# A change to a kernel

A Trainium2 kernel in Tile. Each change is traced through the code before it is run; then its result is given, and at the end why.

## The inputs

From the reference program:

~~~python
kernel_name = 'mk_adaln_attn_ffn_d1_seqx_r4_54a91e'
~~~

The reference program's inputs, by name, type and shape:

~~~text
x: float32 [32, 256, 256]
cond_1024: float32 [32, 256]
L0_cond_W1: float32 [256, 256]
L0_cond_b1: float32 [256]
L0_cond_W2: float32 [256, 256]
L0_cond_b2: float32 [256]
L0_attn_Wq: float32 [256, 256]
L0_attn_Wk: float32 [256, 256]
L0_attn_Wv: float32 [256, 256]
L0_attn_Wo: float32 [256, 256]
L0_cond2_base_layer: float32 [256, 256]
L0_cond2_w1: float32 [256, 256]
L0_cond2_b1: float32 [256]
L0_cond2_w2: float32 [256, 4096]
L0_cond2_b2: float32 [4096]
L0_cond2_ln_g: float32 [256]
L0_cond2_ln_b: float32 [256]
L0_ffn_ln1_weight: float32 [256]
L0_ffn_ln1_bias: float32 [256]
L0_ffn_ln2_weight: float32 [256]
L0_ffn_ln2_bias: float32 [256]
L0_ffn_qkv_weight: float32 [384, 256]
L0_ffn_proj_weight: float32 [256, 256]
L0_ffn_router_weight: float32 [256, 8]
L0_ffn_moe_w1: float32 [8, 256, 512]
L0_ffn_moe_w2: float32 [8, 512, 256]
~~~

## The kernel

This version passes the check below. Parts that the changes do not touch are left out, as marked.

~~~python
import math
from contextlib import ExitStack
import concourse.bass as bass
import concourse.tile as tile
from concourse import mybir
from concourse.masks import make_identity
from concourse._compat import with_exitstack
F32 = mybir.dt.float32
I32 = mybir.dt.int32
BF16 = mybir.dt.bfloat16
AF = mybir.ActivationFunctionType
ALU = mybir.AluOpType
AX = mybir.AxisListType
PSUM = bass.MemoryType.PSUM
DRAM = bass.MemoryType.DRAM
P = 128
S = 32
T = 256
D = 256
RANK = 8
NKV, QPK, HD = 4, 4, 16
NE, FF = 8, 512
NTOK = S * T
NJ = NTOK // P
NSG = NJ // 4
CAP = int(math.ceil(NTOK * 2 / NE * 1.25))
BLK = 256
SURE = CAP // T
PACK = NJ // 4
NR = 3 * 4 * SURE
EARLYB = 11
NB = 2 * NTOK // BLK + NE - 1 + EARLYB - 8
PLANS = (54, 62, NB)
AHEAD = 20
HALF = 2.3
EARLY = 3
IDBASE = 96 * 128
DR = D + NE
X1, X2, RS, NM, WX = 0, DR, 2 * DR, 2 * DR + 1, 2 * DR + 2
NEG = -3.0e38
EPS = 1e-5
@with_exitstack
def block_kernel(ctx: ExitStack, tc: tile.TileContext, a: dict, out: bass.AP):
    nc = tc.nc
    const = ctx.enter_context(tc.tile_pool(name="const", bufs=1))
    dram = ctx.enter_context(tc.tile_pool(name="dram", bufs=1, space=DRAM))
    xx_d = dram.tile([T, S, WX], F32, name="xx_d")
    z2_d = dram.tile([NTOK, D], F32, name="z2_d")
    res_d = dram.tile([NSG, P, 4 * D], F32, name="res_d")
    y_d = dram.tile([NB * BLK, D], F32, name="y_d")
    ident = const.tile([P, P], F32, name="ident")
    make_identity(nc, ident)
    neghalf = const.tile([P, 4], F32, name="neghalf")
    nc.vector.memset(neghalf, -0.5)
    ones_f = const.tile([P, P], F32, name="ones_f")
    nc.vector.memset(ones_f, 1.0)
    rwp = const.tile([P, 2, NE], F32, name="rwp")
    wp2 = const.tile([P, 2, DR], F32, name="wp2")
    rsum_wb = const.tile([P, 2, NE], F32, name="rsum_wb")
    def load(pool, name, shape, src, eng=None):
        t = pool.tile(shape, F32, name=name)
        (eng or nc.sync).dma_start(out=t, in_=src)
        return t
    def rstd_of(pool, mv, n, parts=P):
        ve = pool.tile([P, n], F32, name="ve")
        nc.gpsimd.tensor_scalar(ve[:parts], mv[:parts, :, 1], EPS, None, ALU.add)
        rs = pool.tile([P, n], F32, name="rs")
        nc.gpsimd.tensor_tensor(rs[:parts], ve[:parts], neghalf[:parts, :n], ALU.pow)
        return rs
    def stats(pool, mv, i, src, parts=P):
        st = pool.tile([P, nc.vector.BN_STATS_DIM], F32, name="st")
        nc.vector.bn_stats(st[:parts], src)
        nc.vector.bn_aggr(mv[:parts, i, :], st[:parts])
    xxp = ctx.enter_context(tc.tile_pool(name="xxp", bufs=EARLY))
    live2 = [{} for _ in range(NSG)]
    def fetch_steps(sg, lo, hi):
        src = xx_d[16 * sg : 16 * sg + 16].rearrange("(j b) s e -> b s j e", j=4)
        for b in range(4):
            nc.sync.dma_start(
                out=live2[sg]["xx"][32 * b + lo : 32 * b + hi], in_=src[b, lo:hi]
            )
    with ExitStack() as c1:
        k1 = c1.enter_context(tc.tile_pool(name="k1", bufs=1))
        w1 = c1.enter_context(tc.tile_pool(name="w1", bufs=2))
        pa = c1.enter_context(tc.tile_pool(name="pa", bufs=2, space=PSUM))
        live = [{} for _ in range(S)]
        def halves(name, src):
            return load(k1, name, [P, 2, src.shape[1]], src.rearrange("(c p) o -> p c o", p=P))
        def load_x(s):
            v = live[s]
            v["xt"] = w1.tile([P, 2, T], F32, name="xt", bufs=4)
            nc.sync.dma_start(out=v["xt"], in_=a["x_t"][s].rearrange("(c p) t -> p c t", p=P))
            v["xs"] = w1.tile([P, 2, D], F32, name="xs", bufs=6)
            nc.sync.dma_start(out=v["xs"], in_=a["x"][s].rearrange("(c p) d -> p c d", p=P))
        cond = load(k1, "cond", [S, D], a["cond"])
        w1t = halves("w1t", a["cond_w1t"])
        vec = load(k1, "vec", [P, 2, 5], a["vec"])
        w2t = halves("w2t", a["cond_w2t"])
        wq, wk = halves("wq", a["wq"]), halves("wk", a["wk"])
        load_x(0)
        wv, wot = halves("wv", a["wv"]), halves("wot", a["wot"])
        load_x(1)
        c2w1 = halves("c2w1", a["c2_w1"])
        c2b2 = load(k1, "c2b2", [P, 2, 2, RANK], a["c2_b2"])
        c2w2 = k1.tile([P, 2, 2, RANK * D], F32, name="c2w2")
        for f in range(2):
            nc.sync.dma_start(
                out=c2w2[:, :, f, :],
                in_=a["c2_w2"].rearrange("(c p) (f o) -> p c f o", p=P, f=2)[:, :, f, :],
            )
            if f == 0:
                load_x(2)
        rw = halves("rw", a["rw"])
        ln = load(const, "ln", [P, 2, 4], a["ln"])
        base_t = halves("base_t", a["base_t"])
        base = k1.tile([P, 2, DR], F32, name="base")
        nc.sync.dma_start(
            out=base[:, :, :D], in_=a["base"].rearrange("(c p) o -> p c o", p=P)
        )
        nc.sync.dma_start(out=wp2[:, :, :D], in_=a["wp2"])
        wp2t = load(k1, "wp2t", [P, 2, 2, P], a["wp2t"].rearrange("(c p) g k -> p c g k", p=P))
        cb1, cb2, c2b1, lng, lnb = (vec[:, :, i] for i in range(5))
        gate1 = k1.tile([P, 2, S], F32, name="gate1")
        ab = k1.tile([P, 2, 2, S, 2, 32], F32, name="ab")
        nc.gpsimd.memset(ab, 0.0)
        m_qk = k1.tile([P, 2, D], F32, name="m_qk")
        w_vo = k1.tile([P, 2, D], F32, name="w_vo")
        cmask = k1.tile([P, 3, P], F32, name="cmask")
        nc.gpsimd.memset(cmask, 0.0)
        for blk in (0, 2):
            nc.gpsimd.affine_select(
                out=cmask[:, blk, :], in_=cmask[:, blk, :], compare_op=ALU.is_ge,
                fill=NEG, base=0, pattern=[[-1, P]], channel_multiplier=1,
            )
        def dense(w, src):
            ps = pa.tile([P, 2, S], F32, name="ps_d", tag="b")
            for m in range(2):
                for c in range(2):
                    nc.tensor.matmul(
                        ps[:, m, :], lhsT=w[:, c, m * P : (m + 1) * P], rhs=src[:, c, :],
                        start=(c == 0), stop=(c == 1),
                    )
            return ps
        def turned(src):
            ps = pa.tile([P, 2, S], F32, name="ps_c", tag="d")
            for c in range(2):
                nc.tensor.transpose(ps[:, c, :], src[:, c * P : (c + 1) * P], ident[:S, :S])
            return ps
        def gates():
            cond_t = k1.tile([P, 2, S], F32, name="cond_t")
            nc.vector.tensor_copy(cond_t, turned(cond))
            ps = dense(w1t, cond_t)
            pre = k1.tile([P, 2, S], F32, name="pre")
            sg = k1.tile([P, 2, S], F32, name="sg")
# ... lines 155 to 159 left out
            hid = k1.tile([P, 2, S], F32, name="hid")
# ... lines 161 to 167 left out
        def folded(dst, lhs, rhs, scale):
            ps = pa.tile([P, 2, D], F32, name="ps_w", tag="c")
            for m in range(2):
                for c in range(2):
                    nc.tensor.matmul(
                        ps[:, m, :], lhsT=lhs[:, c, m * P : (m + 1) * P], rhs=rhs[:, c, :],
                        start=(c == 0), stop=(c == 1),
                    )
            nc.vector.tensor_scalar(dst, ps, scale, None, ALU.mult)
        def condition():
            mv = k1.tile([P, 1, 2], F32, name="mv")
            stats(k1, mv, 0, cond, S)
            rs = rstd_of(k1, mv, 1, S)
            zc = k1.tile([S, D], F32, name="zc")
# ... lines 182 to 185 left out
            ae_t = k1.tile([P, 2, S], F32, name="ae_t")
# ... lines 187 to 192 left out
            hg = k1.tile([P, 2, S], F32, name="hg")
            for c in range(2):
                nc.scalar.activation(hg[:, c, :], ps[:, c, :], AF.Gelu, bias=c2b1[:, c : c + 1])
            return hg
        def factors(hg, f, m):
            pf = pa.tile([P, RANK, S], F32, name="ps_f", tag="d")
# ... lines 199 to 210 left out
        brt = k1.tile([P, S // 2, NE], F32, name="brt")
        def routed():
            rwb = k1.tile([P, 2, 2, NE], F32, name="rwb")
# ... lines 214 to 219 left out
            p_b = pa.tile([P, 2, NE], F32, name="p_b", tag="d")
# ... lines 221 to 227 left out
            p_r = pa.tile([P, S // 2, NE], F32, name="p_r", tag="d")
# ... lines 229 to 235 left out
            nc.vector.tensor_copy(brt, p_r)
            return rwb
        def routed2(rwb):
            p_w = pa.tile([P, 2, NE], F32, name="p_w", tag="d")
# ... lines 240 to 246 left out
            p_c = pa.tile([P, 2, NE], F32, name="p_c", tag="d")
# ... lines 248 to 252 left out
        def turn_factors(s):
            p_ab = pa.tile([P, 2, 2, P], F32, name="p_ab", tag="d")
# ... lines 255 to 261 left out
            abt = w1.tile([P, 4 * P + NE], F32, name="abt")
# ... lines 263 to 265 left out
        def scale_y(s):
            v = live[s]
            yt = v["yt"] = w1.tile([P, 2, T], F32, name="yt")
            for c in range(2):
                nc.scalar.activation(
                    yt[:, c, :], v["xt"][:, c, :], AF.Copy, scale=gate1[:, c, s : s + 1]
                )
        def project(s):
            v = live[s]
            yt = v["yt"]
            p_z = pa.tile([P, 2, T], F32, name="p_z", tag="b")
# ... lines 277 to 282 left out
            zt = v["zt"] = w1.tile([P, 2, T], F32, name="zt")
            nc.vector.tensor_copy(zt, p_z)
            p_v = pa.tile([P, 2, D], F32, name="p_v", tag="c")
# ... lines 286 to 291 left out
            vs = v["vs"] = w1.tile([P, 2, D], F32, name="vs")
            nc.scalar.copy(vs, p_v)
        def layers(s):
            v = live[s]
            layer = v["layer"] = w1.tile([P, 2, DR], F32, name="layer")
            ps = [pa.tile([P, DR], F32, name=f"p_l{m}", tag="d") for m in range(2)]
            for m in range(2):
                q = slice(32 * (2 * (s % 2) + m), 32 * (2 * (s % 2) + m) + RANK)
                nc.tensor.matmul(
                    ps[m], lhsT=v["abt"][q, m * P : (m + 1) * P], rhs=v["abt"][q, 2 * P :],
                    start=True, stop=True,
                )
            for m in range(2):
                nc.vector.tensor_tensor(layer[:, m, :], ps[m], base[:, m, :], ALU.add)
        rows = []
        for i in range(3):
            t = k1.tile([P, 2, WX], F32, name=f"o12_{i}")
            nc.gpsimd.memset(t[:, :, D:DR], 0.0)
            rows.append(t)
        def softmax(s):
            v = live[s]
            yt, zt = v["yt"], v["zt"]
            p_s = pa.tile([P, 3, P], F32, name="p_s", tag="b")
# ... lines 315 to 324 left out
            sc = v["sc"] = w1.tile([P, 3, P], F32, name="sc")
            nc.vector.tensor_tensor(sc, p_s, cmask, ALU.add)
            nmax = w1.tile([P, 2], F32, name="nmax")
            nc.vector.tensor_reduce(nmax[:, 0:1], sc[:, 0, :], AX.X, ALU.max, negate=True)
            nc.vector.tensor_reduce(nmax[:, 1:2], sc[:, 1:3, :], AX.XY, ALU.max, negate=True)
            ssum = w1.tile([P, 2], F32, name="ssum")
# ... lines 331 to 335 left out
            rsum = v["rsum"] = w1.tile([P, 2], F32, name="rsum")
            nc.vector.reciprocal(rsum, ssum)
        def transpose_p(s):
            v = live[s]
            p_t = pa.tile([P, 3, P], F32, name="p_t", tag="a")
            for blk in range(3):
                nc.tensor.transpose(p_t[:, blk, :], v["sc"][:, blk, :], ident)
            pt = v["pt"] = w1.tile([P, 3, P], F32, name="pt")
            nc.scalar.copy(pt, p_t)
        def attend(s):
            v = live[s]
            pt, vs = v["pt"], v["vs"]
            p_o = pa.tile([P, 2, D], F32, name="p_o", tag="c")
            nc.tensor.matmul(p_o[:, 0, :], lhsT=pt[:, 0, :], rhs=vs[:, 0, :], start=True, stop=True)
            for t in range(2):
# ... lines 351 to 353 left out
                )
            o12 = v["o12"] = rows[s % 3]
            for t in range(2):
                nc.vector.scalar_tensor_tensor(
# ... lines 358 to 360 left out
        def transpose_x1(s):
            v = live[s]
            p_y = pa.tile([P, 2, T], F32, name="p_y", tag="a")
            for c in range(2):
                for t in range(2):
                    nc.tensor.transpose(
                        p_y[:, c, t * P : (t + 1) * P], v["o12"][:, t, c * P : (c + 1) * P],
                        ident,
                    )
            x1t = v["x1t"] = w1.tile([P, 2, T], F32, name="x1t")
            nc.scalar.copy(x1t, p_y)
        def low_rank(s):
            v = live[s]
            o12 = v["o12"]
            mv = w1.tile([P, 2, 2], F32, name="mv1")
            for t in range(2):
                p_2 = pa.tile([P, DR], F32, name="p_2", tag="c")
                for c in range(2):
                    nc.tensor.matmul(
                        p_2, lhsT=v["x1t"][:, c, t * P : (t + 1) * P],
                        rhs=v["layer"][:, c, :], start=(c == 0), stop=(c == 1),
                    )
                nc.vector.tensor_tensor(o12[:, t, X2:RS], p_2, o12[:, t, :DR], ALU.add)
                stats(w1, mv, t, o12[:, t, X2 : X2 + D])
            rs = rstd_of(w1, mv, 2)
            nc.gpsimd.tensor_copy(o12[:, :, RS], rs)
            nm = w1.tile([P, 2], F32, name="nm")
            nc.gpsimd.tensor_tensor(nm, mv[:, :, 0], rs, ALU.mult)
            nc.gpsimd.tensor_scalar(o12[:, :, NM], nm, -1.0, None, ALU.mult)
            nc.gpsimd.dma_start(
                out=xx_d[:, s, :].rearrange("(t p) e -> p t e", p=P), in_=o12
            )
# ... lines 393 to 398 left out
        for s in range(S + 1):
# ... lines 400 to 411 left out
            if s == 5:
                bothp = const.tile([P, 1 + NE * NJ], BF16, name="both")
                both = bothp[:, 1:].rearrange("p (e j) -> p e j", e=NE)
                nc.vector.memset(bothp[:, 0:1], 0.0)
                fresh = const.tile([P, NE, NJ], BF16, name="fresh")
                nc.vector.memset(fresh, 1.0)
                nc.vector.memset(fresh[:, :, 0], 0.0)
                scale_g = const.tile([P, NSG], F32, name="scale_g")
# ... lines 420 to 424 left out
                rev = const.tile([P, NE], F32, name="rev")
# ... lines 426 to 429 left out
                def bf(name, src):
                    t = const.tile(src.shape, BF16, name=name)
                    nc.vector.tensor_copy(t, src)
                    return t
                with tc.tile_pool(name="cst", bufs=1) as cst:
                    same = cst.tile([P, 4, S], F32, name="same")
                    lowb = cst.tile([P, 4, S], F32, name="lowb")
# ... lines 437 to 446 left out
                    lows = cst.tile([P, 4, S], F32, name="lows")
# ... lines 448 to 454 left out
                    ones = cst.tile([P, P], F32, name="ones")
                    nc.vector.memset(ones, 1.0)
                    lowp = cst.tile([P, P], F32, name="lowp")
                    nc.gpsimd.affine_select(
                        out=lowp, in_=ones, compare_op=ALU.is_gt, fill=0.0, base=0,
                        pattern=[[1, P]], channel_multiplier=-1,
                    )
                    icolf = cst.tile([P, P], F32, name="icolf")
                    nc.gpsimd.iota(
                        icolf, pattern=[[1, P]], base=0, channel_multiplier=0,
                        allow_small_or_imprecise_dtypes=True,
                    )
                    same = bf("same_b", same).rearrange("p b s -> p (b s)")
                    lowb = bf("lowb_b", lowb).rearrange("p b s -> p (b s)")
                    lows = bf("lows_b", lows).rearrange("p b s -> p (b s)")
                    ones = bf("ones_b", ones)
                    lowp = bf("lowp_b", lowp)
                    irowf = cst.tile([P, 2 * NB], F32, name="irowf")
                    nc.gpsimd.iota(
                        irowf, pattern=[[1, 2 * NB]], base=0, channel_multiplier=0,
                        allow_small_or_imprecise_dtypes=True,
                    )
                    icol = bf("icol_b", icolf.unsqueeze(2).to_broadcast([P, P, 8]))
                    irow = bf("irow_b", irowf)
                freshg = const.tile([P, NE, NSG + 1], BF16, name="freshg")
                nc.vector.memset(freshg, 1.0)
                nc.vector.memset(freshg[:, :, 0], 0.0)
                freshg = freshg.rearrange("p e g -> p (e g)")
                freshc = const.tile([P, NE, PACK], BF16, name="freshc")
                nc.vector.memset(freshc, 1.0)
                nc.vector.memset(freshc[:, :, 0], 0.0)
                rowbits = const.tile([P, NJ], I32, name="rowbits")
                nc.gpsimd.iota(rowbits, pattern=[[P, NJ]], base=IDBASE, channel_multiplier=1)
                nc.vector.tensor_scalar(rowbits, rowbits, 16, None, ALU.logical_shift_left)
                rb2 = const.tile([P, NJ, 2], BF16, name="rb2")
                nc.vector.tensor_copy(
                    rb2, rowbits.bitcast(F32).unsqueeze(2).to_broadcast([P, NJ, 2])
                )
                rb2c = const.tile([P, PACK, 2], BF16, name="rb2c")
                for q in range(3):
                    for b in range(4):
                        r = SURE * (4 * q + b)
                        nc.sync.dma_start(
                            out=rb2c[r : r + SURE],
                            in_=rb2[32 * b : 32 * b + SURE, PACK * q : PACK * (q + 1)],
                        )
                prow = const.tile([P, 1], F32, name="prow")
                nc.gpsimd.iota(
                    prow, pattern=[[0, 1]], base=0, channel_multiplier=1,
                    allow_small_or_imprecise_dtypes=True,
                )
                prow_s = const.tile([P, 1], F32, name="prow_s")
                nc.vector.tensor_scalar(prow_s, prow, float(BLK), None, ALU.mult)
                wqkv = load(const, "wqkv", [P, 2, 384], a["wqkv"].rearrange("(c p) m -> p c m", p=P))
                kmask = const.tile([P, 2, 2], F32, name="kmask")
                nc.vector.tensor_reduce(
                    kmask.rearrange("p g b -> p b g"),
                    ident.rearrange("p (h b g d) -> p b g h d", h=2, b=2, g=2), AX.XY, ALU.add,
                )
                nc.vector.tensor_scalar(kmask, kmask, 1.0 / math.sqrt(HD), None, ALU.mult)
                tmask = const.tile([P, 2, S], F32, name="tmask")
                nc.gpsimd.memset(tmask, 0.0)
                vbd = []
                for i in range(5):
                    vb = const.tile([P, NKV, 4, HD + 1], F32, name=f"vbd{i}")
                    nc.vector.memset(vb, 0.0)
                    vbd.append(vb)
                for b in range(4):
                    q = slice(32 * b, 32 * b + 32)
                    for vb in vbd:
                        nc.vector.memset(vb[q, :, b, HD:], 1.0)
                    nc.gpsimd.affine_select(
                        out=tmask[q], in_=tmask[q], compare_op=ALU.is_ge, fill=NEG, base=0,
                        pattern=[[0, 2], [-1, S]], channel_multiplier=1,
                    )
            if s == 29:
                for sg in range(EARLY):
                    live2[sg]["xx"] = xxp.tile([P, 4, WX], F32, name="xx")
                    fetch_steps(sg, 0, 28)
            if s > 0:
                transpose_x1(s - 1)
            if 0 < s < S - 1:
                scale_y(s + 1)
            if s > 0:
                low_rank(s - 1)
            if s < S:
                transpose_p(s)
            if s + 1 < S:
                project(s + 1)
            if s < S and s % 2 == 0:
                turn_factors(s)
            if s < S:
                layers(s)
                attend(s)
    keep = ctx.enter_context(tc.tile_pool(name="keep", bufs=1))
    ln1w, ln1b, ln2w, ln2b = (ln[:, :, i] for i in range(4))
    wall = keep.tile([P, NE, 2, FF * 2], F32, name="wall")
    hot1 = keep.tile([P, NE, NJ], BF16, name="hot1")
    prob = keep.tile([P, NJ, 2], F32, name="prob")
    gap = keep.tile([P, NJ], F32, name="gap")
    yrow = keep.tile([P, NJ, 2], I32, name="yrow")
    src_row = keep.tile([P, NB, 2], I32, name="src_row")
    eids = [keep.tile([1, P], I32, name=f"eid{i}") for i in range(2)]
    plan = keep.tile([P, 1], I32, name="plan")
    logits = keep.tile([P, NJ, NE], F32, name="logits")
    hot1c = keep.tile([P, NE, PACK], BF16, name="hot1c")
    bothc = keep.tile([P, 2 + NE * PACK], BF16, name="bothc")
    slots1 = keep.tile([P, NJ, 2], F32, name="slots1")
    in1 = keep.tile([P, NE, 3 * PACK], BF16, name="in1")
    other = keep.tile([P, NE, 3 * PACK], BF16, name="other")
    nc.gpsimd.memset(slots1, 0.0)
    nc.gpsimd.memset(in1, 0.0)
    nc.gpsimd.memset(bothc[:, :2], 0.0)
    ep = ctx.enter_context(tc.tile_pool(name="ep", bufs=1))
    xts = [ep.tile([P, 2, BLK], F32, name=f"xt{i}") for i in range(2)]
    hts = [ep.tile([P, 4, BLK], F32, name=f"ht{i}") for i in range(2)]
    yss = [ep.tile([P, 2, D], F32, name=f"ys{i}") for i in range(2)]
    warm = ep.tile([P, 1], F32, name="warm")
    o2 = ctx.enter_context(tc.tile_pool(name="o2", bufs=2))
    ereg = nc.vector.alloc_register("ereg")
    xgs, wcs = [], []
    def gather(n):
        for h in range(2):
            nc.gpsimd.indirect_dma_start(
                out=xgs[n % 4][:, h, :], out_offset=None,
                in_=z2_d[: 3 * PACK * P, :] if n < EARLYB else z2_d[:, :],
                in_offset=bass.IndirectOffsetOnAxis(ap=src_row[:, n, h : h + 1], axis=0),
            )
    def weights(n):
        eid, at_ = (eids[0], n) if n < EARLYB else (eids[1], n - EARLYB)
        nc.vector.load(ereg, eid[0:1, at_ : at_ + 1], bass_reorder=False)
        e = nc.vector.snap(ereg, min_val=0, max_val=NE - 1)
        nc.vector.tensor_copy(
            wcs[n % 2].rearrange("p a f -> p (a f)"),
            wall[:, bass.ds(e, 1), :, :].rearrange("p e a f -> p (e a f)"),
        )
    def turn_in(n, ps):
        for c in range(2):
            for h in range(2):
                nc.tensor.transpose(
                    ps[:, c, h, :], xgs[n % 4][:, h, c * P : (c + 1) * P], ident
                )
        for c in range(2):
            nc.vector.tensor_scalar(
                xts[n % 2][:, c, :], ps[:, c].rearrange("p h s -> p (h s)"),
                ln2w[:, c : c + 1], ln2b[:, c : c + 1], ALU.mult, ALU.add,
            )
    def hidden(n, f2, ps):
        we1 = wcs[n % 2][:, 0].rearrange("p (c f) -> p c f", c=2)
        for i in range(2):
            f = 2 * f2 + i
            for c in range(2):
                nc.tensor.matmul(
                    ps[:, i, :], lhsT=we1[:, c, f * P : (f + 1) * P],
                    rhs=xts[n % 2][:, c, :], start=(c == 0), stop=(c == 1),
                )
        nc.scalar.activation(
            hts[n % 2][:, 2 * f2 : 2 * f2 + 2, :], ps, AF.Gelu_apprx_tanh
        )
    def result(n, ps):
        we2 = wcs[n % 2][:, 1].rearrange("p (c d) -> p c d", c=4)
        for h in range(2):
            for f in range(4):
                nc.tensor.matmul(
                    ps[:, h, :], lhsT=hts[n % 2][:, f, h * P : (h + 1) * P],
                    rhs=we2[:, f, :], start=(f == 0), stop=(f == 3),
                )
        nc.scalar.copy(yss[n % 2], ps)
        nc.sync.dma_start(
            out=y_d[BLK * n : BLK * (n + 1), :].rearrange("(p h) d -> p h d", h=2),
            in_=yss[n % 2],
        )
    todo = []
    def advance(us):
        while todo and us > 0:
            cost = next(todo[0], "end")
            if cost == "end":
                todo.pop(0)
            elif cost is None:
                break
            else:
                us -= cost
    order = ctx.enter_context(ExitStack())
    order.enter_context(tc.manual_schedule())
    with ExitStack() as c2:
        w2 = c2.enter_context(tc.tile_pool(name="w2", bufs=2))
        pb = c2.enter_context(tc.tile_pool(name="pb", bufs=2, space=PSUM))
        tiles = [{} for _ in range(NJ)]
        def transposed(src, dst, c, w, b):
            ps = pb.tile([P, 4 * P], F32, name="ps_n", tag="a")
            for j in range(4):
                nc.tensor.transpose(
                    ps[:, j * P : (j + 1) * P], src[:, j, c * P : (c + 1) * P], ident
                )
            nc.scalar.activation(
                dst[:, c, :], ps, AF.Identity, bias=b[:, c : c + 1], scale=w[:, c : c + 1]
            )
        def fetch(sg):
            if sg < EARLY:
                return fetch_steps(sg, 28, S)
            v = live2[sg]
            v["xx"] = (w2 if sg % 4 == EARLY else xxp).tile(
                [P, 4, WX], F32, name="xx", bufs=1 if sg % 4 == EARLY else EARLY
            )
            nc.sync.dma_start(
                out=v["xx"],
                in_=xx_d[16 * sg : 16 * sg + 16].rearrange("(j b) s e -> (b s) j e", j=4),
            )
        def normalise(sg, j):
            v = live2[sg]
            if j == 0:
                v["z"] = w2.tile([P, 4, D], F32, name="z")
            nc.scalar.activation(
                v["z"][:, j, :], v["xx"][:, j, X2 : X2 + D], AF.Identity,
                bias=v["xx"][:, j, NM : NM + 1], scale=v["xx"][:, j, RS : RS + 1],
            )
        def turn(sg, c):
            v = live2[sg]
            if c == 0:
                v["lnt"] = w2.tile([P, 2, 4 * P], F32, name="lnt")
            transposed(v["z"], v["lnt"], c, ln1w, ln1b)
        def project(n):
            v, j = tiles[n], n % 4
            ps = pb.tile([P, 384], F32, name="p_qkv", tag="q")
            for c in range(2):
                nc.tensor.matmul(
                    ps, lhsT=live2[n // 4]["lnt"][:, c, j * P : (j + 1) * P],
                    rhs=wqkv[:, c, :], start=(c == 0), stop=(c == 1),
                )
            qk = v["qk"] = w2.tile([P, 10, S], F32, name="qk", bufs=3)
            nc.vector.transpose(qk.rearrange("p n s -> p (n s)"), ps[:, :320])
            vb = vbd[n % 5]
            for b in range(4):
                q = slice(32 * b, 32 * b + 32)
                nc.scalar.copy(
                    vb[q, :, b, :HD], ps[q, 320:].rearrange("p (g d) -> p g d", g=NKV)
                )
            kb = v["kb"] = w2.tile([P, 2, 4, S], F32, name="kb", bufs=3)
            nc.gpsimd.tensor_tensor(
                kb, qk[:, 8:, :].unsqueeze(2).to_broadcast([P, 2, 4, S]),
                kmask.rearrange("p g b -> p (g b)").unsqueeze(1).unsqueeze(3)
                .to_broadcast([P, 2, 4, S]),
                ALU.mult,
            )
        def scores(n):
            v = tiles[n]
            p_s = v["p_s"] = pb.tile([P, 2, 4 * P], F32, name="p_sc", tag="s", bufs=1)
            for gp in range(2):
                for h in range(2):
                    q = slice(64 * h, 64 * h + 64)
                    nc.tensor.matmul(
                        p_s[:, h, P * gp : P * (gp + 1)],
                        lhsT=v["qk"][q, 4 * gp : 4 * gp + 4, :].rearrange("p h s -> p (h s)"),
                        rhs=v["kb"][q, gp].rearrange("p n t -> p (n t)"), start=True, stop=True,
                    )
        def mask(n):
            v = tiles[n]
            p_s = v["p_s"]
            sc = v["sc"] = w2.tile([P, 16, S], F32, name="sc2", bufs=3)
            hgt = [P, 2, 4, 2 * S]
            nc.vector.tensor_tensor(
                sc.rearrange("p (g h b) t -> p h g (b t)", g=4, h=2),
                p_s[:, :, : 2 * P].rearrange("p h (g t) -> p h g t", g=4),
                tmask.rearrange("p b t -> p (b t)").unsqueeze(1).unsqueeze(1).to_broadcast(hgt),
                ALU.add,
            )
            mx = w2.tile([P, 16], F32, name="mx", bufs=3)
            nc.vector.tensor_reduce(mx, sc, AX.X, ALU.max)
            nc.gpsimd.tensor_tensor(
                sc, sc, mx.unsqueeze(2).to_broadcast([P, 16, S]), ALU.subtract
            )
        def turn_scores(n):
            v = tiles[n]
            ps = pb.tile([P, NKV, P], F32, name="ps_t", tag="a")
            for g in range(NKV):
                nc.tensor.transpose(
                    ps[:, g, :], v["sc"][:, 4 * g : 4 * g + 4, :].rearrange("p b t -> p (b t)"),
                    ident,
                )
            v["pt"] = w2.tile([P, NKV, P], F32, name="pt2")
            nc.scalar.activation(v["pt"], ps, AF.Exp)
        def values(n):
            v = tiles[n]
            p_a = pb.tile([P, 2, 4, 2, HD + 1], F32, name="p_av", tag="v", bufs=1)
# ... lines 739 to 744 left out
            rsm = w2.tile([P, 16], F32, name="rsm")
            nc.vector.reciprocal(rsm, pa16[:, :, HD])
            av = w2.tile([P, 16, HD], F32, name="av")
# ... lines 748 to 750 left out
            ao = v["ao"] = w2.tile([P, 2, P], F32, name="ao")
# ... lines 752 to 754 left out
        def output(n):
            v, j = live2[n // 4], n % 4
            xx = v["xx"]
            if j == 0:
                v["h1"] = o2.tile([P, 4, DR], F32, name="h1", bufs=3)
                v["mv2"] = o2.tile([P, 4, 2], F32, name="mv2")
                v["res"] = o2.tile([P, 4, D], F32, name="res", bufs=3)
                for w, o in ((a["moe_w1"], 0), (a["moe_w2"], 1)):
                    if n % 8 == 0:
                        c = 2 if o == 0 else 4
                        nc.sync.dma_start(
                            out=wall[:, n // 8, o, :].rearrange("p (c f) -> p c f", c=c),
                            in_=w[n // 8].rearrange("(c p) f -> p c f", p=P),
                        )
            h1 = v["h1"][:, j, :]
            p_p = pb.tile([P, DR], F32, name="p_pr", tag="p", bufs=1)
            for gp in range(2):
# ... lines 772 to 774 left out
                )
            nc.vector.tensor_tensor(h1, p_p, xx[:, j, X2:RS], ALU.add)
            nc.gpsimd.tensor_tensor(v["res"][:, j, :], h1[:, :D], xx[:, j, :D], ALU.add)
            stats(w2, v["mv2"], j, h1[:, :D])
        def normalise2(sg):
            v = live2[sg]
            rs2 = rstd_of(o2, v["mv2"], 4)
            nm2 = o2.tile([P, 4], F32, name="nm2")
            nc.gpsimd.tensor_tensor(nm2, v["mv2"][:, :, 0], rs2, ALU.mult)
            nc.gpsimd.tensor_scalar(nm2, nm2, -1.0, None, ALU.mult)
            v["rs2"], v["nm2"] = rs2, nm2
        def rows2(sg, j):
            v = live2[sg]
            nc.scalar.activation(
                v["h1"][:, j, :D], v["h1"][:, j, :D], AF.Identity, bias=v["nm2"][:, j : j + 1],
                scale=v["rs2"][:, j : j + 1],
            )
        def judge(sg):
            v = live2[sg]
            rs2, nm2 = v["rs2"], v["nm2"]
            je = [P, 4, NE]
            lg = logits[:, 4 * sg : 4 * sg + 4, :]
            of_mean = o2.tile(je, F32, name="of_mean")
# ... lines 798 to 808 left out
        def store(sg):
            v = live2[sg]
            nc.sync.dma_start(
                out=z2_d[4 * P * sg : 4 * P * (sg + 1), :].rearrange("(j p) d -> p j d", p=P),
                in_=v["h1"][:, :, :D],
            )
            nc.sync.dma_start(
                out=res_d[sg], in_=v["res"].rearrange("p j d -> p (j d)")
            )
        def route(first, n):
# ... lines 819 to 821 left out
            def tmp(name, shape):
                return o2.tile([P, 16] + shape, F32, name=name)[:, :n]
            def over_e(t):
                return t.unsqueeze(2).to_broadcast(je)
            revb = rev.unsqueeze(1).to_broadcast(je)
            hots = [
                hot1[:, :, js].rearrange("p e j -> p j e"),
                o2.tile([P, 16, NE], BF16, name="r_hot")[:, :n],
            ]
            left, val = lg, []
            cost = 0.22 if n > 8 else 0.19
            for k in range(2):
                vk = tmp(f"r_v{k}", [])
# ... lines 835 to 859 left out
        def at(i, first, f, *args):
            sg = (i - first) // 4
            if (i - first) % 4 == 0 and 0 <= sg < NSG:
                f(sg, *args)
        def by_expert(t):
            return t[:, : NE * PACK].rearrange("p (e j) -> p e j", e=NE)
        def packed(q):
            yield from route(PACK * q, PACK)
            for b in range(4):
                r = SURE * (4 * q + b)
                for t, u in ((both, by_expert(bothc[:, 2:])), (hot1, hot1c)):
                    nc.sync.dma_start(
                        out=u[r : r + SURE],
                        in_=t[32 * b : 32 * b + SURE, :, PACK * q : PACK * (q + 1)],
                    )
        def early():
            yield None
            mem = w2.tile([P, 4, D], F32, name="z").rearrange("p a b -> p (a b)")
            used = [0]
            def cut(n, dtype=F32):
                words = n if dtype is not BF16 else (n + 1) // 2
                t = mem[:, used[0] : used[0] + words]
                used[0] += words
                return (t if dtype is F32 else t.bitcast(dtype))[:, :n]
            ej = [NR, NE, PACK]
            def over_j(t):
                return t[:NR].unsqueeze(2).to_broadcast(ej)
            prec = cut(NE * PACK, BF16)
            chosen = bothc[:, 2:]
# ... lines 889 to 895 left out
            ps = pb.tile([P, 4 * P], F32, name="ps_c", tag="a")
# ... lines 897 to 949 left out
            none, col = cut(n2), cut(2 * n2, BF16)
            where, pi, ci, hi = (cut(n2, I32) for _ in range(4))
            part = cut(n2, BF16)
            nc.vector.tensor_scalar(
# ... lines 954 to 958 left out
            )
            split(pi[:NR], ci[:NR], hi[:NR], part[:NR], col[:NR], where[:NR])
            yield 0.9
            for q in range(3):
                for b in range(4):
                    r, rows = SURE * (4 * q + b), slice(32 * b, 32 * b + SURE)
                    js = slice(PACK * q, PACK * (q + 1))
                    nc.sync.dma_start(
                        out=slots1[rows, js, :].rearrange("p j k -> p (j k)"),
                        in_=slots[r : r + SURE],
                    )
                    nc.sync.dma_start(
                        out=in1[rows, :, js], in_=by_expert(inc)[r : r + SURE]
                    )
            late, cnt, cnti = cut(NE), cut(1), cut(1, I32)
# ... lines 974 to 994 left out
            ps = pb.tile([P, 4 * P], F32, name="p_c2", tag="q")
# ... lines 996 to 1003 left out
        def columns(out, col, n):
            k = col.shape[1] // 2
            dims = [col.shape[0], k, n // 2, 2]
            nc.vector.tensor_tensor(
                out.rearrange("p (k n h) -> p k n h", k=k, h=2),
                irow[: dims[0], :n].rearrange("p (n h) -> p n h", h=2).unsqueeze(1)
                .to_broadcast(dims),
                col.rearrange("p (k h) -> p k h", h=2).unsqueeze(2).to_broadcast(dims),
                ALU.is_equal,
            )
        def numbered(rows, bits):
            k = bits.shape[1]
            rows = rows.rearrange("p (k n h) -> p k n h", k=k, h=2)
            nc.vector.tensor_tensor(
                rows, rows, bits.unsqueeze(2).to_broadcast(rows.shape), ALU.mult
            )
        def split(pi, ci, hi, part, col, where):
            nc.vector.tensor_scalar(
                pi, where, 1, P - 1, ALU.logical_shift_right, ALU.bitwise_and
# ... lines 1023 to 1026 left out
            )
            nc.vector.tensor_scalar(hi, where, 1, 0, ALU.bitwise_and, ALU.bitwise_or)
            dims = [*ci.shape, 2]
            nc.vector.tensor_tensor(
                col.rearrange("p (k h) -> p k h", h=2), ci.unsqueeze(2).to_broadcast(dims),
                hi.unsqueeze(2).to_broadcast(dims), ALU.add,
            )
        def rows_of(table, tab, rows):
            nc.vector.tensor_scalar(tab, table.bitcast(I32), 16, None, ALU.logical_shift_right)
            nc.vector.tensor_scalar(
                rows.rearrange("p n h -> p (n h)"), tab, IDBASE, 0, ALU.subtract, ALU.max
            )
        def experts_of(late, cnt, cnti, diag, i=0, ps=None):
# ... lines 1040 to 1046 left out
            if ps is None:
                ps = pb.tile([P, 4 * P], F32, name="p_eid", tag="a")
# ... lines 1049 to 1051 left out
        for i in range(-13, NJ + 1):
# ... lines 1053 to 1062 left out
            if 0 <= i < NJ:
                values(i)
            advance(0.2 if i < 3 * PACK + 2 else 1.4)
            if i == NJ:
                hidden(0, 0, pb.tile([P, 2, BLK], F32, name="ps_h", tag="a"))
            if 0 <= i - 1 < NJ:
                output(i - 1)
            if i == NJ:
                hidden(0, 1, pb.tile([P, 2, BLK], F32, name="ps_h", tag="a"))
            if 0 <= i + 2 < NJ:
                scores(i + 2)
            if i == NJ - 1:
                turn_in(0, pb.tile([P, 2, 2, P], F32, name="ps_x0", tag="q"))
# ... lines 1076 to 1091 left out
            if i == NJ - 3:
                while not begun:
                    advance(99)
                room = [xxp.tile([P, 4, WX], F32, name="xx") for _ in range(3)]
# ... lines 1096 to 1106 left out
    pc = ctx.enter_context(tc.tile_pool(name="pc", bufs=1, space=PSUM))
    p_x = pc.tile([P, 2, 2, P], F32, name="ps_xt")
    p_hs = [pc.tile([P, 2, BLK], F32, name=f"ps_h{i}") for i in range(2)]
    p_ys = [pc.tile([P, 2, D], F32, name=f"ps_y{i}") for i in range(2)]
    with tc.tile_pool(name="rt", bufs=1) as rt, tc.tile_pool(
        name="rw", bufs=4
    ) as rwk, tc.tile_pool(name="rt_ps", bufs=1, space=PSUM) as rps:
        ej = [P, NE, NJ]
        flat = "p g e -> p (g e)"
        def t1(name, n=NSG, dtype=F32):
            return rt.tile([P, n, NE], dtype, name=name)
        def by_tile(t):
            return t.rearrange("p g e -> p e g").unsqueeze(3).to_broadcast([P, NE, NSG, 4])
        def over_j(t):
            return t.unsqueeze(3).to_broadcast([P, NE, NSG, 4])
        def earlier(name, src):
            t = rt.tile(ej, BF16, name=name)
            nc.vector.tensor_tensor_scan(
                t.rearrange("p e j -> p (e j)"), src[:, :-1],
                fresh.rearrange("p e j -> p (e j)"), 0.0, ALU.add, ALU.mult,
            )
            return t
        def rest():
            pre = earlier("pre", bothp)
            yield 1.2
            tot = rt.tile([P, NE], BF16, name="tot")
            nc.vector.tensor_tensor(tot, pre[:, :, NJ - 1], both[:, :, NJ - 1], ALU.add)
            keptp = rt.tile([P, 1 + NE * NJ], BF16, name="kept")
# ... lines 1135 to 1137 left out
            p_row = rps.tile(ej, F32, name="p_row", tag="long")
# ... lines 1139 to 1144 left out
            for js, t in ((slice(0, 3 * PACK), other), (slice(3 * PACK, NJ), both)):
                nc.vector.scalar_tensor_tensor(
                    kept[:, :, js], p_row[:, :, js], float(CAP),
                    t if t is other else t[:, :, js], ALU.is_lt, ALU.mult,
                )
            yield 0.75
# ... lines 1151 to 1153 left out
            p_run = rps.tile([P, NSG + 1, NE], F32, name="p_run", tag="small")
# ... lines 1155 to 1164 left out
            p_rank = rps.tile(ej, F32, name="p_rank")
# ... lines 1166 to 1192 left out
            cand = rt.tile([P, 1 + NE * (NSG + 1)], F32, name="cand")
# ... lines 1194 to 1199 left out
            last = rt.tile([P, NE, NSG + 1], F32, name="last")
# ... lines 1201 to 1204 left out
            jump = rt.tile([P, NE, NSG], F32, name="jump")
# ... lines 1206 to 1208 left out
            slot = rt.tile(ej, F32, name="slot")
# ... lines 1210 to 1230 left out
            slots = rt.tile([P, n2], F32, name="slots")
            slotk = slots.rearrange("p (j k) -> p j k", k=2)
            sums = rt.tile([P, NJ], F32, name="sums")
# ... lines 1234 to 1237 left out
            of_k = rt.tile(ej, F32, name="of_k")
# ... lines 1239 to 1245 left out
            none = rt.tile([P, n2], F32, name="none")
# ... lines 1247 to 1249 left out
            where = rt.tile([P, n2], I32, name="where")
            nc.vector.scalar_tensor_tensor(where, slots, -1.0, none, ALU.add, ALU.add)
            part = rt.tile([P, n2], BF16, name="part")
            col = rt.tile([P, 2 * n2], BF16, name="col")
            ints = [rt.tile([P, n2], I32, name=f"int{i}") for i in range(3)]
            split(*ints, part, col, where)
            yield 1.7
            late = rt.tile([P, NSG * NE], F32, name="late")
# ... lines 1258 to 1260 left out
            yield from experts_of(
                late, rt.tile([P, 1], F32, name="cnt"), rt.tile([P, 1], I32, name="cnti"),
                rt.tile([P, P], BF16, name="diag"), 1,
                rps.tile([P, P], F32, name="p_eid", tag="small"),
            )
            nbc = 2 * (NB - EARLYB)
            p_tab = rps.tile([P, nbc], F32, name="p_tab", tag="long")
            ready = []
            for g in range(n2 // 8 + 1):
# ... lines 1270 to 1276 left out
                if g < n2 // 8:
                    oh = rwk.tile([P, P, 8], BF16, name="oh")
# ... lines 1279 to 1283 left out
                    wid = rwk.tile([P, 8, nbc], BF16, name="wid")
# ... lines 1285 to 1287 left out
                    for j in range(4):
                        w = wid[:, 2 * j : 2 * j + 2].rearrange("p i n -> p (i n)")
                        if j == 3 and g % 2:
                            numbered(w, rb2[:, 4 * g + j : 4 * g + j + 1])
                        else:
                            nc.scalar.activation(
                                w, w, AF.Copy,
# ... lines 1295 to 1297 left out
                    ready.append((oh, wid, g))
                    if g % 2 or g == n2 // 8 - 1:
                        yield None
            rows_of(p_tab, rt.tile([P, nbc], I32, name="tab"), src_row[:, EARLYB:, :])
            begun.append(True)
            yield 0.6
            over = rt.tile([P, NSG], F32, name="over")
# ... lines 1305 to 1308 left out
            most = rt.tile([P, 1], F32, name="most")
            nc.vector.tensor_reduce(most, over, AX.X, ALU.max)
            small = rt.tile([P, len(PLANS) - 1], F32, name="small")
# ... lines 1312 to 1317 left out
            half = rt.tile([P, NJ], F32, name="half")
# ... lines 1319 to 1324 left out
            moved = rt.tile([P, n2], F32, name="moved")
# ... lines 1326 to 1337 left out
        for n in range(AHEAD):
            if n:
                for f2 in range(2):
                    hidden(n, f2, p_hs[f2])
            else:
                at(65, 5, normalise2)
                at(66, 6, judge)
# ... lines 1345 to 1372 left out
    def experts(count, ready, w3):
        groups = [{} for _ in range(NSG)]
        def fetch_rows(j):
            g, i = j // 4, j % 4
            v = groups[g]
            if i == 0:
                v["rs"] = w3.tile([P, 4, D], F32, name="rs")
                nc.sync.dma_start(
                    out=v["rs"].rearrange("p j d -> p (j d)"), in_=res_d[g]
                )
            upto = ready[g] * BLK
            for k in range(2):
                yg = v[i, k] = w3.tile([P, D], F32, name=f"yg{k}", bufs=8)
# ... lines 1386 to 1389 left out
        def combine(j):
            g, i = j // 4, j % 4
            v = groups[g]
            if i == 0:
                v["ot"] = w3.tile([P, 4, D], F32, name="ot")
            for k in range(2):
                nc.vector.scalar_tensor_tensor(
                    v["ot"][:, i, :], v[i, k], prob[:, j, k : k + 1],
                    v["rs"][:, i, :] if k == 0 else v["ot"][:, i, :], ALU.mult, ALU.add,
                )
            if i == 3:
                for b in range(4):
                    nc.sync.dma_start(
                        out=out_v[b, :, 4 * g : 4 * g + 4, :],
                        in_=v["ot"][32 * b : 32 * b + 32],
                    )
        fetched, due = 0, []
        for n in range(AHEAD, count):
# ... lines 1408 to 1417 left out
            for _ in range(2):
                if fetched < NJ and ready[fetched // 4] <= n:
                    fetch_rows(fetched)
                    due.append((n + 2, fetched))
                    fetched += 1
        while due or fetched < NJ:
            while fetched < NJ and len(due) < 8:
                fetch_rows(fetched)
# ... lines 1426 to 1428 left out
    def arm(count, ready):
        with tc.tile_pool(name="w3", bufs=2) as w3, tc.manual_schedule():
            experts(count, ready, w3)
    which = nc.values_load(plan[0:1, 0:1], min_val=0, max_val=len(PLANS) - 1)
    with ExitStack() as elses:
        for i, count in enumerate(PLANS):
            if i == len(PLANS) - 1:
                arm(count, [min(EARLYB + 4 * g + 11, NB) for g in range(NSG)])
            else:
                with tc.If(which == i) as cmp:
                    arm(count, [AHEAD + (count - AHEAD) * (g + 1) // NSG for g in range(NSG)])
                elses.enter_context(cmp.Else())
def _layout(i):
    import numpy as np
    def col(v):
        return v.reshape(2, P).T
    w2 = i["L0_cond2_w2"].reshape(D, 2, D, RANK).transpose(0, 1, 3, 2).reshape(D, 2 * RANK * D)
    b2 = i["L0_cond2_b2"].reshape(2, 2, P, RANK).transpose(2, 0, 1, 3)
# ... lines 1447 to 1449 left out
    wp = i["L0_ffn_proj_weight"].reshape(D, 2, 2, QPK, HD).transpose(3, 2, 4, 1, 0)
    return {
        "x": i["x"], "x_t": i["x"].transpose(0, 2, 1), "cond": i["cond_1024"],
        "cond_w1t": i["L0_cond_W1"].T, "cond_w2t": i["L0_cond_W2"].T,
# ... lines 1454 to 1467 left out
def kernel(**inputs):
# ... lines 1469 to 1473 left out
    for name, v in _layout({k: np.asarray(v) for k, v in inputs.items()}).items():
        v = np.ascontiguousarray(v)
        arrays[f"in_{name}_dram"] = v
        args[name] = nc.dram_tensor(
            f"in_{name}_dram", v.shape, mybir.dt.from_np(v.dtype), kind="ExternalInput"
        ).ap()
    out = nc.dram_tensor("out_0_dram", (S, T, D), F32, kind="ExternalOutput").ap()
    with tile.TileContext(nc) as tc:
        block_kernel(tc, args, out)
    r = run_bass_kernel_spmd(nc, [arrays], core_ids=[0])
    return r.results[0]["out_0_dram"]
~~~

## The check

Each version is built for the chip and then run in the instruction-level simulator with its race detector on. The run must end, and the outputs must be finite and agree with the reference within bounds. A version can fail by a data race, a semaphore race, a deadlock, NaN or inf, wrong values, a read of memory that it has not written, or a refusal by the build. The simulator fills memory that was never written with NaN and refuses most reads of bytes that still belong to an earlier tile. Tile gives a tile its slot at its first write; tiles of one tag take their slots in the order in which the code first writes them, while other ready work may be reordered; a deadlock over slots is found when the kernel is built.

## Change 1, to the kernel above

~~~diff
--- before.py
+++ after.py
@@ -73,10 +73,10 @@
         nc.vector.bn_aggr(mv[:parts, i, :], st[:parts])
     xxp = ctx.enter_context(tc.tile_pool(name="xxp", bufs=EARLY))
     live2 = [{} for _ in range(NSG)]
-    def fetch_steps(sg, lo, hi):
+    def fetch_steps(sg, lo, hi, eng=None):
         src = xx_d[16 * sg : 16 * sg + 16].rearrange("(j b) s e -> b s j e", j=4)
         for b in range(4):
-            nc.sync.dma_start(
+            (eng or nc.sync).dma_start(
                 out=live2[sg]["xx"][32 * b + lo : 32 * b + hi], in_=src[b, lo:hi]
             )
     with ExitStack() as c1:
@@ -527,6 +527,17 @@
                         out=tmask[q], in_=tmask[q], compare_op=ALU.is_ge, fill=NEG, base=0,
                         pattern=[[0, 2], [-1, S]], channel_multiplier=1,
                     )
+            if s == S - 1:
+                fetch_steps(0, 28, S - 1, nc.scalar)
+            if s == S:
+                for sg in range(EARLY):
+                    for b in range(4):
+                        (nc.sync if b % 2 else nc.scalar).dma_start(
+                            out=live2[sg]["xx"][32 * b + S - 1 : 32 * (b + 1)],
+                            in_=rows[(S - 1) % 3][16 * sg + b : 16 * (sg + 1) : 4, 0, :],
+                        )
+                    if sg + 1 < EARLY:
+                        fetch_steps(sg + 1, 28, S - 1, nc.scalar)
             if s == 29:
                 for sg in range(EARLY):
                     live2[sg]["xx"] = xxp.tile([P, 4, WX], F32, name="xx")
@@ -651,7 +662,7 @@
             )
         def fetch(sg):
             if sg < EARLY:
-                return fetch_steps(sg, 28, S)
+                return
             v = live2[sg]
             v["xx"] = (w2 if sg % 4 == EARLY else xxp).tile(
                 [P, 4, WX], F32, name="xx", bufs=1 if sg % 4 == EARLY else EARLY
~~~

### Trace

1. The diff, hunk by hunk.
 - `fetch_steps` gains `eng=None`; its four DMAs per call go out on `eng or nc.sync`. It touches DRAM tile `xx_d` and SBUF tile `live2[sg]["xx"]` (pool `xxp`, tag `xx`).
 - Two blocks enter the `for s in range(S + 1)` loop, after the `s == 5` block and before `if s == 29`. At s = 31, `fetch_steps(0, 28, S - 1, nc.scalar)`. At s = 32, for sg 0..2, four small DMAs from `rows[(S - 1) % 3]` into partition 32b+31 of `xx`, and `fetch_steps(sg + 1, 28, S - 1, nc.scalar)` for sg 0 and 1.
 - `fetch(sg)` for sg < 3 returns without issuing anything; the old `fetch_steps(sg, 28, S)` is gone.
 - No PSUM bank, no new tag and no hand-written semaphore is touched.

2. Engine choice. The new DMAs go out on `nc.scalar` and `nc.sync`, both of which are hardware descriptor paths for plain copies. Both sides are F32, so no cast is involved. That part is legal.

3. Does `live2[sg]["xx"]` exist when the new blocks use it? The block `if s == 29` creates the three tiles and fetches steps 0..27 into them. The loop reaches 29 before 31, so although the new text stands above it, the names are bound. Three tiles sit in `bufs=EARLY` = 3 slots, and the count is unchanged.

4. Coverage of the three tiles after the change. For each b, partitions 32b+0..27 come at s = 29, 32b+28..30 from `fetch_steps(sg, 28, 31)`, and 32b+31 from the direct DMA. For sg 0 the middle piece comes at s = 31; for sg 1 and 2 it comes at s = 32 from `sg + 1 < EARLY`. All 32 steps of all 4 values of b are written, so removing the fetch leaves no gap in the destination.

5. Indices of the direct DMA. `fetch_steps` maps token 16·sg + 4j + b to partition 32b+s, column j. `low_rank` stores token t·128 + p from `o12[p, t]`. The source `16 * sg + b : 16 * (sg + 1) : 4` with t = 0 yields tokens 16sg+b, +4, +8, +12. For sg = 2, b = 3 that is 35, 39, 43, 47, below 128, so t = 0 is right. The stepped partitions are in dim 0 of the source. The destination is [1, 4, WX] and the source [4, WX]: 4·WX elements on each side in the same order. The leading 1 differs; whether the builder compares rank strictly is not shown, so the verdict does not rest on it. Source row (31) % 3 = 1 is `rows[1]`, the buffer of step 31.

6. Which steps of `xx_d` have been written when each fetch is traced? The printed order inside one trip is: the `s == 5` block, the new blocks, the `s == 29` block, `transpose_x1(s - 1)`, `scale_y`, `low_rank(s - 1)`, then `transpose_p`, `project`, `turn_factors`, `layers`, `attend`. The write is in `low_rank`: `nc.gpsimd.dma_start(out=xx_d[:, s, :]...)`.
 - First trip, s = 0: `low_rank` is not called.
 - s = 1: `low_rank(0)` writes step 0.
 - s = 28: step 27 is written. At s = 29, the old fetch reads 0..27, before `low_rank(28)`. Its upper bound 28 equals s - 1, exactly what exists.
 - s = 30: `low_rank(29)` writes step 29.
 - s = 31: the new `fetch_steps(0, 28, 31)` reads steps 28, 29 and 30. `low_rank(30)` stands later in the same trip.

7. Can step 30 still be in place for that read? Dependencies follow traced order: a read traced before a write gives the write a wait on the read, never the reverse. So the DMA for b = 0..3 reads `xx_d[4j + b, 30, :]` before any instruction has written those bytes, and `low_rank(30)`'s store is held behind it. No other printed line writes `xx_d`; its single writer is inside `low_rank`. The left-out lines 400 to 411 stand at the head of the trip, but step 30's second half `o12[:, :, X2:]` needs `x1t` of step 30, which `transpose_x1(30)` makes only later in the trip. The read therefore covers bytes never written, on every schedule.

8. What follows from it? Partitions 30, 62, 94 and 126 of `live2[0]["xx"]` take the unwritten contents. `normalise(0, j)` then uses them as input, `bias` and `scale`. Nothing refetches them, since `fetch(0)` now returns at once. If the DMA itself is let through, its fill value NaN spreads from there.

9. The s = 32 copies from `rows[1]`. `attend(31)` ran in trip 31, after `o12 = rows[s % 3]`, so the first-stage columns hold step 31. Columns `X2:RS`, `RS` and `NM` are written in `low_rank(31)`, which stands later in trip 32. At the copy they hold what `low_rank(28)` left in `rows[1]`, the previous user of index 1. These are finite values of the wrong step: a second, separate fault that would give wrong values for step 31 in sg 0..2.

10. `fetch_steps(1, 28, 31)` and `fetch_steps(2, 28, 31)` in trip 32. `low_rank(30)` was traced in trip 31, so steps 28..30 are written and Tile puts the wait between the store and the read. This part closes.

11. Races and deadlock. `rows[1]` is read by the new DMAs and then written by `low_rank(31)`; Tile tracks that write after read and adds the semaphore. The Trainium skill's DMA page says a dependent DMA needs the earlier one's completion semaphore, and here Tile generates it from tracked accesses. No slot is claimed anew, so no cycle over slots arises.

12. Weighing. The fault of step 7 is certain and comes first in time: in trip 31 a DMA reads step 30 of `xx_d` before it exists. Step 9's stale statistics come one trip later and give only finite errors. The remaining doubt is naming: the fill may be reported as NaN rather than as a read of unwritten memory. The forecast is a read of memory never written.

Verdict before the run: it reads memory that it has not written, or goes out of bounds (chance of passing: 4 in 100).

### Result

The version produced NaN or inf.

~~~text
NonfiniteError: xx_d_60 has 2120 nan elements, 33.33333333333333%
~~~

## Trying a fix

Step 7 found it: one `xx_d` read has 3 steps × 4 columns × WX = 530, or 6360 elements; unwritten step 30 gives 2120, the message's 33.33%. Both blocks must follow `low_rank(s - 1)`; that also mends step 9's stale copies from `rows[1]`.

~~~diff
--- before.py
+++ after.py
@@ -528,4 +528,14 @@
                         pattern=[[0, 2], [-1, S]], channel_multiplier=1,
                     )
+            if s == 29:
+                for sg in range(EARLY):
+                    live2[sg]["xx"] = xxp.tile([P, 4, WX], F32, name="xx")
+                    fetch_steps(sg, 0, 28)
+            if s > 0:
+                transpose_x1(s - 1)
+            if 0 < s < S - 1:
+                scale_y(s + 1)
+            if s > 0:
+                low_rank(s - 1)
             if s == S - 1:
                 fetch_steps(0, 28, S - 1, nc.scalar)
@@ -539,14 +549,4 @@
                     if sg + 1 < EARLY:
                         fetch_steps(sg + 1, 28, S - 1, nc.scalar)
-            if s == 29:
-                for sg in range(EARLY):
-                    live2[sg]["xx"] = xxp.tile([P, 4, WX], F32, name="xx")
-                    fetch_steps(sg, 0, 28)
-            if s > 0:
-                transpose_x1(s - 1)
-            if 0 < s < S - 1:
-                scale_y(s + 1)
-            if s > 0:
-                low_rank(s - 1)
             if s < S:
                 transpose_p(s)
~~~

At s = 31 the store of step 30 now precedes the read, and at s = 32 `low_rank(31)` has filled `rows[1]` before the copies, so Tile orders both. No tile, slot or byte is added, and the copies' shapes already passed the build. The remaining risk is a fault in the stepped-partition copies that the NaN hid; their index arithmetic holds by step 5, so a pass is expected. Chance of passing: 90 in 100.

The patched version passed the check.

The run confirms that with both blocks after `low_rank(s - 1)` no NaN remains and the outputs agree with the reference; the patched version was not run on a chip. The patch cures the fault and keeps each DMA of the change, with the fetch for sg 0 still in trip 31. No run tested the move of the `rows[1]` copies alone, so that half rests on the code. The printed code shows no other place to mend.

## Why change 1 failed

Tile orders accesses as they are traced: a store that stands after a read waits for it, and cannot feed it. The same rule covers a tile: a copy traced before a column is written takes the column's earlier contents. The NaN fill comes from the check's terms. Before the change, `fetch` read steps 28 to 31 after the loop, behind every store. By the code a chip would normalise stale DRAM bytes.

The trace in hindsight. The predicted cause was right: step 7 decided it, with the call order listed in step 6. Step 12 doubted only how the fault would be reported, and its forecast and the verdict chose a read of unwritten memory; the result reports NaN, so that choice was wrong. Step 5 left the [1, 4, WX] against [4, WX] shapes open; the failing version already got through the build with them, and the patched version passed with them. The second fault, in step 9, is real by the code, but the message did not show it. The deciding steps 6 and 7 hold; that no left-out line stores step 30 earlier is borne out by the message's 2120 elements, which are the whole of step 30 in one read.

To carry over. When a fetch is moved up into the loop that produces its data, write down for the index that is stored last the trip and the line that store it, and check that this store is traced before the fetch; do the same for each column of a buffer copied directly.
